# A change to a kernel

A Trainium2 kernel in raw Bass. Each change is traced through the code before it is run; then its result is given, and at the end why.

## The inputs

From the reference program:

~~~python
kernel_name = 'mk_decoder_preln_d1_seqx_r4_8a4c88'
~~~

The reference program's inputs, by name, type and shape:

~~~text
x: float32 [4, 1024, 256]
ctx_1024: float32 [4, 154, 256]
L0_attn_W_in: float32 [256, 1024]
L0_attn_conv_w: float32 [512, 4]
L0_attn_conv_b: float32 [512]
L0_attn_W_x: float32 [512, 32]
L0_attn_W_dt: float32 [512, 512]
L0_attn_b_dt: float32 [512]
L0_attn_A_log: float32 [512, 16]
L0_attn_D: float32 [512]
L0_attn_W_out: float32 [512, 256]
L0_xattn_hW: float32 [256, 256]
L0_xattn_hb: float32 [256]
L0_xattn_cW: float32 [256, 256]
L0_xattn_cb: float32 [256]
L0_xattn_qW: float32 [256, 256]
L0_xattn_qb: float32 [256]
L0_xattn_kW: float32 [256, 256]
L0_xattn_kb: float32 [256]
L0_xattn_vW: float32 [256, 256]
L0_xattn_vb: float32 [256]
L0_xattn_oW: float32 [256, 256]
L0_xattn_ob: float32 [256]
L0_ffn_norm_weight: float32 [256]
L0_ffn_gate_weight: bfloat16 [8, 256]
L0_ffn_gate_bias: bfloat16 [8]
L0_ffn_mlp1_weight: bfloat16 [8, 512, 256]
L0_ffn_mlp1_bias: bfloat16 [8, 512]
L0_ffn_mlp2_weight: bfloat16 [8, 256, 256]
L0_ffn_mlp2_bias: bfloat16 [8, 256]
~~~

## The kernel

This version passes the check below. Parts that the changes do not touch are left out, as marked.

~~~python
from contextlib import ExitStack
import concourse.bass as bass
from concourse import mybir
F32 = mybir.dt.float32
BF16 = mybir.dt.bfloat16
U32 = mybir.dt.uint32
ACT = mybir.ActivationFunctionType
ALU = mybir.AluOpType
AX_X = mybir.AxisListType.X
P = 128
HALF = 512
EPS = 1e-5
# ... lines 13 to 15 left out
def decoder_layer(nc, t, out):
    B, S, D = t["x"].shape
    DI = t["W_dt"].shape[0]
    N = t["A_log"].shape[1]
    KTAPS = t["conv_w"].shape[1]
    PAD = KTAPS - 1
    E = t["gate_wT"].shape[1]
    I = t["mlp2_wT"].shape[1]
    LK = t["ctxT"].shape[1] // B
    DK, CT, TT = D // P, DI // P, S // P
    NH = S // HALF
    TH = TT // NH
    KEYS = LK // 2
# ... lines 29 to 38 left out
    with ExitStack() as ctx:
# ... lines 40 to 56 left out
        norm_w = sb("norm_w", [P, D])
# ... lines 58 to 64 left out
        minus_half = sb("minus_half", [P, TT])
        iota = sb("iota", [P, 1, E])
        shift = sb("shift", [P, 3])
        xt = sb("xt", [P, TT, D])
        xnT = sb("xnT", [P, DK, S])
# ... lines 70 to 76 left out
        xn_a = stage[:, :, D:2 * D]
        xn_c = stage[:, :, 0:D]
        xc16 = sb("xc16", [P, TT, D], BF16)
# ... lines 80 to 83 left out
        ve = sb("ve", [P, TT])
        rstd = sb("rstd", [P, TT])
        ssq = sb("ssq", [P, TT])
        mx = sb("mx", [P, TT])
        negm = sb("negm", [P, TT])
        rsum = sb("rsum", [P, TT])
# ... lines 90 to 99 left out
        TANH_AT = 8192
        NORM_AT = TANH_AT - 8 * TT
        stats = work[:, NORM_AT:NORM_AT + 6 * TT].rearrange("p (a n) -> p a n", n=6)
        mv = work[:, NORM_AT + 6 * TT:TANH_AT].rearrange("p (a n) -> p a n", n=2)
        assert 6912 + S <= NORM_AT
        tanh = work[:, TANH_AT:TANH_AT + 2 * S].rearrange("p (r t) -> p r t", r=2)
        xcT = dt[:, 0:DK, :]
        probs = work[:, 0:TT * LK].rearrange("p (a k) -> p a k", a=TT)
        probsT = work[:, 2048:4096].rearrange("p (k t) -> p k t", k=2)
        square = work[:, 4096:5120].bitcast(BF16).rearrange("p (a d) -> p a d", a=TT)
        nf = work[:, 5120:6144].bitcast(BF16).rearrange("p (a d) -> p a d", a=TT)
# ... lines 111 to 148 left out
        ps = ctx.enter_context(nc.psum_tensor("ps", [P, 8, HALF], F32))
# ... lines 150 to 163 left out
        x_in = [sem("x_in0"), sem("x_in1")]
# ... lines 165 to 174 left out
        ve_ready = [sem(f"ve_ready{n}") for n in range(4)]
        rstd_ready = [sem(f"rstd_ready{n}") for n in range(4)]
        xn_a_ready = sem("xn_a_ready")
        xn_c_ready = sem("xn_c_ready")
        mm_ready = sem("mm_ready")
        act_freed = sem("act_freed")
        dve_freed = sem("dve_freed")
# ... lines 182 to 203 left out
        mix_taken = sem("mix_taken")
        out_ready = sem("out_ready")
        gate_tanh = sem("gate_tanh")
        gated = [sem("gated_low"), sem("gated_high")]
        negm_ready = sem("negm_ready")
        exp_probs = sem("exp_probs")
        probs_ready = sem("probs_ready")
        x16_ready = sem("x16_ready")
        ssq_ready = sem("ssq_ready")
        nf_ready = sem("nf_ready")
        gap_ready = sem("gap_ready")
        gap_exp = sem("gap_exp")
# ... lines 216 to 249 stand in the diff
                return ps[:, self.banks[self.jobs.index(job)], :]
            def wait_mm(self, eng, job):
                eng.wait_ge(mm_ready, self.before[0] + self.jobs.index(job) + 1)
            def wait_taken(self, eng, job):
                by_dve = job in self.taken[1]
                eng.wait_ge(dve_freed if by_dve else act_freed,
                            self.before[1 + by_dve] + self.taken[by_dve].index(job) + 1)
            def wait_bank(self, eng, job):
                i = self.jobs.index(job)
                same = [n for n in range(i) if self.banks[n] == self.banks[i]]
                if same:
                    self.wait_taken(eng, self.jobs[same[-1]])
            def wait_all_taken(self, eng):
                for by_dve, freed in enumerate((act_freed, dve_freed)):
                    if self.taken[by_dve]:
                        self.wait_taken(eng, self.taken[by_dve][-1])
# ... lines 266 to 316 left out
        def _(sp):
# ... lines 318 to 328 left out
            for dst, name in ((w_x, "W_x"), (w_dt, "W_dt"), (w_out, "W_out")):
                sp.dma_start(dst[:, :, :], t[name].rearrange("(k p) n -> p k n", p=P)).then_inc(w_early, 16)
# ... lines 331 to 340 left out
            sp.dma_start(norm_w[:, :], t["norm_w"].partition_broadcast(P)).then_inc(w_late, 16)
# ... lines 342 to 344 left out
            sp.dma_start(vod.rearrange("(b p) f -> p b f", p=KEYS),
                         vo_all.rearrange("p (b f) -> p b f", b=B)).then_inc(fold_stored, 16)
# ... lines 347 to 349 left out
            def phases(ph):
                r, b = ph.c_row, ph.a_row
                if r is not None and b is not None:
                    ph.wait_mm(sp, ("Y", CT - 1, NH - 1))
                    sp.sem_inc(passed, 1)
                    load_x(b, xn_a, x_in)
                if r is not None:
                    ph.wait_taken(sp, ("V", TT - 1, 0))
                    sp.dma_start(x2d[bass.ds(r * S, S), :].rearrange("(a p) d -> p a d", p=P),
                                 xt[:, :, :]).then_inc(x2_stored, 16)
                if b is not None:
# ... lines 361 to 364 left out
                    sp.dma_start(rows[0:1, 0:LK], k_rowd[bass.ds(b, 1), :]).then_inc(kv_loaded, 16)
                    ph.wait_taken(sp, ("B", 0, NH - 1))
                    sp.dma_start(bd[bass.ds(b * N, N), :], bc_sb[0:N, :]).then_inc(b_stored, 16)
                if r is not None:
                    wait_apart(sp, x2_stored, r * 16 + 16)
                    wait_apart(sp, x16_ready, r * TT + TT)
                    if b is not None:
                        load_x(b, xt, [xt_loaded, xt_loaded])
                    ph.wait_taken(sp, ("CT", 0, NH - 1))
# ... lines 374 to 377 left out
            def loop(b, bp):
# ... lines 379 to 389 left out
                for hf in range(2):
                    with sp.Fori(0, ITS) as it:
                        for par in range(2):
# ... lines 393 to 399 left out
                            if bp is not None:
                                wait_apart(sp, aw_ready, state(bp, hf, it, par) * 2 + 2)
                                sp.dma_start(wbc[:, par:par + 1, :],
                                             combd[bass.ds(bp * E + it * 2 + par, 1),
                                                   hf * HALF:(hf + 1) * HALF].partition_broadcast(P)
# ... lines 405 to 411 left out
            sp.wait_ge(out_stored, B * 2 * 16 + STORE_CREDIT)
        @block.gpsimd
        def _(pool):
            pool.sem_inc(dbu_ready, DBU_CREDIT)
            pool.sem_inc(aw_ready, AW_CREDIT)
            for i, value in enumerate((-LIMIT, ALPHA / 2 * LIMIT, 2 * LIMIT)):
                pool.memset(shift[:, i:i + 1], value).then_inc(shift_set, 1)
            pool.memset(ident[:, :], 0.0).then_inc(consts, 1)
            pool.memset(ones, 1.0).then_inc(consts, 1)
            pool.memset(minus_half[:, :], -0.5).then_inc(consts, 1)
            pool.iota(iota[:, 0, :], [[1, E]], base=0, channel_multiplier=0,
                      allow_small_or_imprecise_dtypes=True).then_inc(consts, 1)
            pool.wait_ge(consts, 1)
            pool.affine_select(out=ident[:, :], in_=ident[:, :], compare_op=ALU.not_equal, fill=1.0, base=0,
# ... lines 426 to 434 stand in the diff
                    for c in halves:
                        for d in range(CT // 2):
                            ph.wait_taken(pool, ("Y", d, c))
                            cols = slice(c * HALF, (c + 1) * HALF)
# ... lines 439 to 455 stand in the diff
                        ph.wait_taken(pool, job)
                        cols = slice(c * HALF, (c + 1) * HALF)
                        pool.tensor_tensor(dtu[:, d, cols], dt[:, d, cols], xc[:, d, cols],
                                           ALU.mult).then_inc(dtu_ready, 1)
            def loop(b, bp):
                def weigh(hf, it, par, c):
                    s = unit(bp, hf, it, par, c)
# ... lines 463 to 466 left out
                    pool.tensor_tensor(ex_a[:, c, :], ex_l[:, c, :], wbc[:, 1 - par, :],
                                       ALU.mult).then_inc(aw_ready, 1)
                def body(hf, it, par, c, first):
                    if b is not None:
                        pool.wait_ge(b_loaded[c], state(b, hf, it, par) * 16 + 16)
                        pool.wait_ge(dtu_ready, b * CT * NH + CT * NH)
                        for d in range(CT):
                            pool.wait_ge(scan_done, unit(b, hf, it, par, c) * CT + d + 1)
                            pool.tensor_tensor(dbu[:, d, :], dtu[:, d, c * HALF:(c + 1) * HALF],
                                               b_bc[:, c, :], ALU.mult).then_inc(dbu_ready, 1)
# ... lines 477 to 488 left out
        def _(act):
            act.sem_inc(g_ready, 1)
            act.sem_inc(l_ready, 1)
            for dst, name in ((qwT, "qWT"), (cwT, "cWT"), (kwT, "kWT"), (vwT, "vWT"), (owT, "oWT")):
                act.dma_start(dst, t[name].rearrange("(k p) f -> p k f", p=P)).then_inc(w_fold, 16)
# ... lines 494 to 501 left out
            def scale_weights():
                act.wait_ge(w_early, 4 * 16)
                act.activation(a_neg[:, :], a_log, ACT.Exp).then_inc(act_scaled, 1)
                act.wait_ge(act_scaled, 1)
                act.activation(a_neg[:, :], a_neg[:, :], ACT.Copy, scale=-1.0).then_inc(act_scaled, 1)
                act.activation(w_out[:, :, :], w_out[:, :, :], ACT.Copy, scale=0.5).then_inc(act_scaled, 1)
            def keep_folded(first, last_one):
                act.wait_ge(w_fold, (FOLD_LOADS + 1) * 16)
                for i in range(first, min(last_one, len(fold_jobs))):
# ... lines 511 to 517 left out
                    elif what in "ckv":
                        dst = {"c": cT, "k": kT, "v": vT}[what]
                        last = act.activation(dst[:, k, keys], bank[:, 0:KCH], ACT.Identity,
                                              bias=fbias[:, 1 + "ckv".index(what), k:k + 1])
                    elif what == "KQ":
                        last = act.activation(kq_all[:, c * (B // 2):(c + 1) * (B // 2), k, :],
                                              bank[:, 0:KCH].rearrange("p (b f) -> p b f", b=B // 2), ACT.Copy)
                    elif what == "KROW":
                        last = act.activation(k_row[:, keys], bank[0:1, 0:KCH], ACT.Copy)
                    elif what == "WQO":
                        last = act.activation(w_qo[:, k, :], bank[:, 0:D], ACT.Copy)
                    elif what == "OROW":
                        last = act.activation(o_row[0:1, :], bank[0:1, 0:D], ACT.Copy)
                    else:
                        last = act.activation(vo_all[:, k * D:(k + 1) * D], bank[0:KEYS, 0:D], ACT.Copy)
                    last.then_inc(fold_kept, 1)
            def phases(ph):
                r, b = ph.c_row, ph.a_row
                def conv_in(d):
                    for c in halves:
                        ph.wait_mm(act, ("X", d, c))
                        act.activation(xp[:, d % 2, PAD + c * HALF:PAD + (c + 1) * HALF],
                                       ph.bank(("X", d, c)), ACT.Copy).then_inc(act_freed, 1)
                def silu_tanh(d):
                    act.wait_ge(conv_done, b * CT * KTAPS + (d + 1) * KTAPS)
                    act.activation(tanh[:, d % 2, :], xc[:, d, :], ACT.Tanh).then_inc(tanh_done, 1)
                def soft_exps(batch):
                    for i in batch:
                        act.wait_ge(cap_ready, b * CT * NH + i + 1)
                        act.activation(soft[:, i, :], soft[:, i, :], ACT.Exp).then_inc(soft_exp, 1)
                def soft_logs(batch):
# ... lines 549 to 586 stand in the diff
                            keep_folded((d - 2) * 8, (d - 1) * 8)
                        silu_tanh(d)
                    if r is None:
                        keep_folded(16, len(fold_jobs))
                        scale_weights()
                        act.wait_ge(fold_stored, 3 * 16)
                    for c in halves:
                        ph.wait_mm(act, ("B", 0, c))
                        act.activation(bc_sb[:, c * HALF:(c + 1) * HALF], ph.bank(("B", 0, c))[0:2 * N, :], ACT.Copy
                                       ).then_inc(act_freed, 1)
                if r is not None:
                    for a in range(TT):
                        act.wait_ge(x16_ready, r * TT + a + 1)
                        act.activation(square[:, a, :], xc16[:, a, :], ACT.Square, accum_out=ssq[:, a:a + 1]
                                       ).then_inc(ssq_ready, 1)
# ... lines 602 to 608 stand in the diff
                                       ).then_inc(act_freed, 1)
                if b is not None:
                    soft_exps(range(2, 3))
                if r is not None:
                    act.wait_ge(gap_ready, r + 1)
                    act.activation(tw[:, 1, :], tw[:, 0, :], ACT.Exp).then_inc(gap_exp, 1)
                if b is not None:
                    soft_exps(range(3, 5))
                if r is not None:
                    for c in halves:
                        ph.wait_mm(act, ("CT", 0, c))
                        act.activation(rows[32:32 + E, c * HALF:(c + 1) * HALF], ph.bank(("CT", 0, c))[0:E, :],
                                       ACT.Copy).then_inc(act_freed, 1)
                if b is not None:
                    soft_exps(range(5, BATCH))
                    soft_logs(range(BATCH))
                    soft_exps(range(BATCH, CT * NH))
                    soft_logs(range(BATCH, CT * NH))
                ph.wait_all_taken(act)
            def loop(b, bp):
# ... lines 629 to 631 left out
                def body(hf, it, par, c):
                    def decay(d):
                        wait_apart(act, scan_done, unit(b, hf, it, par, c) * CT + d + 3)
                        act.activation(ps[:, d % 2, :], dt[:, d, c * HALF:(c + 1) * HALF], ACT.Exp,
                                       scale=a_neg[:, bass.ds(it * 2 + (d * N + hf * (N // 2) + par), 1)]
                                       ).then_inc(exp_ready, 1)
                    def gate_in():
                        wait_apart(act, a_ready, s - 1 + A_CREDIT)
                        wait_apart(act, p1_ready, s * 2 + 1)
                        act.activation(ex_g[:, c, :], ps[:, 4, :], ACT.Relu, scale=-1.0,
                                       bias=bias1[:, bass.ds(col, 1)]).then_inc(g_ready, 1)
                    def linear_in():
                        wait_apart(act, aw_ready, s - 1 + AW_CREDIT)
                        wait_apart(act, p1_ready, s * 2 + 2)
                        act.activation(ex_l[:, c, :], ps[:, 5, :], ACT.Relu, scale=-1.0,
                                       bias=bias1[:, bass.ds(col + 2, 1)]).then_inc(l_ready, 1)
                    def gate_tanh_():
                        wait_apart(act, g_ready, s + 2)
                        act.activation(ex_t[:, c, :], ex_g[:, c, :], ACT.Tanh, scale=-ALPHA / 2,
                                       bias=shift[:, 1:2]).then_inc(t_ready, 1)
# ... lines 652 to 655 left out
                    def linear():
                        wait_apart(act, l_ready, s + 2)
                        act.activation(ex_l[:, c, :], ex_l[:, c, :], ACT.Relu, scale=-1.0,
                                       bias=shift[:, 2:3]).then_inc(lin_ready, 1)
# ... lines 660 to 675 left out
                            step()
                for hf in range(2):
                    with act.Fori(0, ITS) as it:
                        for par in range(2):
                            for c in halves:
                                body(hf, it, par, c)
            over_rows(act, phases, loop)
# ... lines 683 to 689 stand in the diff
                links[kind] += 1
                ins.then_inc(chain[kind], 1)
                wait_apart(dve, chain[kind], row * per_row + n)
            dve.sem_inc(scan_done, SCAN_CREDIT)
# ... lines 694 to 712 stand in the diff
                r, b = ph.c_row, ph.a_row
                def convolve(d):
                    ph.wait_mm(dve, ("X", d, NH - 1))
                    ph.wait_taken(dve, ("X", d, NH - 1))
                    if d == 0:
                        dve.wait_ge(pad_ready, b + 1)
                    v, base = xc[:, d, :], b * CT * KTAPS + d * KTAPS
                    dve.tensor_scalar(v, xp[:, d % 2, 0:S], conv_w[:, d, 0:1], chan[:, 0, d:d + 1],
                                      ALU.mult, ALU.add).then_inc(conv_done, 1)
                    for k in range(1, KTAPS):
                        dve.wait_ge(conv_done, base + k)
                        dve.scalar_tensor_tensor(v, xp[:, d % 2, k:k + S], conv_w[:, d, k:k + 1], v,
                                                 ALU.mult, ALU.add).then_inc(conv_done, 1)
                def silu(d):
                    dve.wait_ge(tanh_done, b * CT + d + 1)
                    dve.scalar_tensor_tensor(xc[:, d, :], tanh[:, d % 2, :], 1.0, xc[:, d, :],
                                             ALU.add, ALU.mult).then_inc(xc_ready, 1)
                def cap(i):
                    ph.wait_mm(dve, steps[i])
                    dve.tensor_scalar(soft[:, i, :], ph.bank(steps[i]), chan[:, 1, i // NH:i // NH + 1], STEP_CAP,
                                      ALU.add, ALU.min).then_inc(cap_ready, 1)
                def step(i):
                    _, d, c = steps[i]
                    dve.wait_ge(soft_ready, b * CT * NH + i + 1)
# ... lines 737 to 753 stand in the diff
                        for d in range(CT // 2, CT):
                            ph.wait_taken(dve, ("Y", d, c))
# ... lines 756 to 771 stand in the diff
                        dve.tensor_scalar(conv_w[:, :, :], conv_w[:, :, :], 0.5, None, ALU.mult
                                          ).then_inc(dve_scaled, 1)
                        dve.tensor_scalar(chan[:, 0, :], chan[:, 0, :], 0.5, None, ALU.mult).then_inc(dve_scaled, 1)
                        dve.wait_ge(dve_scaled, 2)
                    for d in (0, 1):
                        convolve(d)
# ... lines 778 to 792 stand in the diff
                        link(ph, "c", dve.reciprocal(rinv[:, tiles], rsum[:, tiles]))
                        for a in range(TT)[tiles]:
                            dve.tensor_scalar(probs[:, a, :], probs[:, a, :], rinv[:, a:a + 1], None, ALU.mult
                                              ).then_inc(probs_ready, 1)
                if b is not None:
                    for d in (2, 3):
                        convolve(d)
# ... lines 800 to 812 stand in the diff
                        dve.tensor_scalar(w2[:, :], w2_raw, -0.5, None, ALU.mult).then_inc(dve_scaled, 1)
                        dve.tensor_copy(bias2[32:32 + E, :], bias2_raw[32:32 + E, :]).then_inc(dve_scaled, 1)
                        dve.tensor_scalar(bias1[:, :], bias1_raw[:, :], -1.0, LIMIT, ALU.mult, ALU.add
                                          ).then_inc(dve_scaled, 1)
                        dve.wait_ge(dve_scaled, 5)
                        dve.wait_ge(fold_stored, 3 * 16)
                    ph.wait_mm(dve, ("C", 0, 0))
                    dve.tensor_copy(c_tok[:, :, :],
# ... lines 821 to 832 stand in the diff
                if r is not None:
                    route(ph)
                if b is not None:
                    for i in range(3, BATCH):
                        cap(i)
                    for i in range(CT * NH):
                        if BATCH <= i + 2 < CT * NH:
                            cap(i + 2)
                        step(i)
                    for job in steps[BATCH:]:
                        _, d, c = job
                        ph.wait_taken(dve, job)
                        dve.tensor_tensor(dtu[:, d, c * HALF:(c + 1) * HALF], dt[:, d, c * HALF:(c + 1) * HALF],
                                          xc[:, d, c * HALF:(c + 1) * HALF], ALU.mult).then_inc(dtu_ready, 1)
                    wait_apart(dve, y_zeroed, b + 1)
            def route(ph):
                r = ph.c_row
                ph.wait_mm(dve, ("G", 0, 0))
                dve.tensor_tensor(lg16[:, :, :], ph.bank(("G", 0, 0))[:, 0:TT * E].rearrange("p (a e) -> p a e", e=E),
                                  gate_b[:, :, :].broadcast_to([P, TT, E]), ALU.add).then_inc(dve_freed, 1)
                ph.wait_taken(dve, ("G", 0, 0))
                link(ph, "c", dve.tensor_copy(lg[:, :, :], lg16[:, :, :]))
                for a in range(TT):
                    ins = dve.max(m8[:, a, :], lg[:, a, :])
                link(ph, "c", ins)
                dve.tensor_tensor(tw[:, 0, :], m8[:, :, 1], m8[:, :, 0], ALU.subtract).then_inc(gap_ready, 1)
                for a in range(TT):
                    ins = dve.max_index(i8[:, a, :], m8[:, a, :], lg[:, a, :])
                link(ph, "c", ins)
                link(ph, "c", dve.tensor_copy(i8f[:, :, :], i8[:, :, :]))
                for n in range(2):
                    ins = dve.tensor_tensor(eq[:, n, :, :], iota[:, :, :].broadcast_to([P, TT, E]),
# ... lines 865 to 870 left out
                for n in range(2):
                    ins = dve.tensor_tensor(eq[:, n, :, :], eq[:, n, :, :],
# ... lines 873 to 875 left out
                dve.tensor_tensor(comb[:, :, :], eq[:, 0, :, :], eq[:, 1, :, :], ALU.add).then_inc(comb_ready, 1)
            def loop(b, bp):
                def accumulate(hf, it, par, c, a):
# ... lines 879 to 881 left out
                    dve.wait_ge(hT_ready, u * TH + a + 1)
                    dve.scalar_tensor_tensor(stage[:, ta, :], ps[:, 2 + a % 2, :], c_tok[:, ta, bass.ds(n, 1)],
                                             stage[:, ta, :], ALU.mult, ALU.add).then_inc(hT_used, 1)
                def finalize(hf, part):
# ... lines 886 to 892 left out
                    elif part == 1:
                        dve.tensor_copy(mix[:, last_half], ps[:, 7, :]).then_inc(mix_taken, 1)
                    elif part == 2:
                        dve.wait_ge(mix_taken, bp * 2 + hf + 2)
                        dve.tensor_tensor(mix[:, :], mix[:, :], flat16, ALU.add).then_inc(mix_added, 1)
# ... lines 898 to 903 left out
                def body(hf, it, par, c, first):
# ... lines 905 to 908 left out
                    for d in range(CT):
                        if b is not None:
# ... lines 911 to 913 left out
                            dve.tensor_tensor_scan(h[:, c, d, :], ps[:, d % 2, :], dbu[:, d, :], start,
                                                   ALU.mult, ALU.add).then_inc(scan_done, 1)
                        if bp is not None and d == CT - 1:
# ... lines 917 to 924 left out
                            dve.scalar_tensor_tensor(ex_t[:, c, :], ex_t[:, c, :], 1.0, ex_g[:, c, :],
                                                     ALU.add, ALU.mult).then_inc(u_ready, 1)
# ... lines 927 to 930 left out
                    if bp is not None:
                        wait_apart(dve, lin_ready, s + 1)
                        dve.wait_ge(u_ready, s + 1)
                        dve.scalar_tensor_tensor(ex_l[:, c, :], ex_l[:, c, :],
                                                 1.0 - LIMIT if b is not None else 1.0 + LIMIT, ex_t[:, c, :],
                                                 ALU.add, ALU.mult).then_inc(a_ready, 1)
# ... lines 937 to 951 left out
        def _(pe):
            pe.sem_inc(p2_ready, P2_CREDIT)
            def fold(ph):
                pe.wait_ge(w_fold, (FOLD_LOADS + 1) * 16)
                pe.wait_ge(consts, 6)
                for i, (what, k, c) in enumerate(fold_jobs):
                    bank = ps[:, (FOLD_BANK + i) % 8, :]
                    cols = slice(k * P, (k + 1) * P)
# ... lines 960 to 964 left out
                    if i < 8:
                        ph.wait_taken(pe, ph.jobs[FOLD_BANK + i - 8])
                    if need:
                        pe.wait_ge(fold_kept, need)
                    pairs = {"WQH": lambda: [(qwT[:, q, cols], hwb[:, q, :]) for q in range(DK)],
# ... lines 970 to 976 left out
                             "VO": lambda: [(vT[:, q, k * KEYS:(k + 1) * KEYS], owT[:, q, :]) for q in range(DK)]
                                   + [(ones[0:1, 0:KEYS], o_row[0:1, :])]}[what]()
                    for n, (left, right) in enumerate(pairs):
                        dst = bank[0:left.shape[1], 0:right.shape[1]]
                        mm = pe.matmul(dst, left, right, start=(n == 0), stop=(n == len(pairs) - 1))
                    mm.then_inc(fold_ready, 1)
            def product(bank, pairs):
                for n, (left, right) in enumerate(pairs):
                    mm = pe.matmul(bank, left, right, start=(n == 0), stop=(n == len(pairs) - 1))
                return mm
            def transposes(ph, job, src, idn):
                _, k, c = job
                ph.wait_bank(pe, job)
                for a in range(TH):
                    mm = pe.transpose(ph.bank(job)[:, a * P:(a + 1) * P], src[:, c * TH + a, k * P:(k + 1) * P],
                                      idn[:, :])
                mm.then_inc(mm_ready, 1)
            def phases(ph):
                r, b = ph.c_row, ph.a_row
                if r is None:
                    pe.wait_ge(consts, 6)
                for job in ph.jobs:
                    {"Z": job_z, "Y": job_y, "O": job_o, "T": job_t, "X": job_x, "T2": job_t2, "Q": job_q,
                     "PT": job_pt, "V": job_v, "B": job_b, "C": job_c, "S": job_s, "N": job_n, "G": job_g,
                     "CT": job_ct}[job[0]](ph, r, b, job)
                ph.wait_all_taken(pe)
            def job_z(ph, r, b, job):
# ... lines 1004 to 1015 stand in the diff
                ph.wait_bank(pe, job)
                if a == 0:
                    pe.wait_ge(act_scaled, 3)
                for count in gated:
                    pe.wait_ge(count, r * CT + (a // TH + 1) * (CT // 2))
                product(ph.bank(job)[:, 0:D], [(xc[:, d, a * P:(a + 1) * P], w_out[:, d, :])
                                               for d in range(CT)]).then_inc(mm_ready, 1)
            def job_t(ph, r, b, job):
                pe.wait_ge(xn_a_ready, b * TT + (job[2] + 1) * TH)
                transposes(ph, job, xn_a, ident)
            def job_x(ph, r, b, job):
                _, d, c = job
# ... lines 1028 to 1030 left out
                ph.wait_taken(pe, ("T", DK - 1, c))
                product(ph.bank(job), [(w_in[:, k, d * P:(d + 1) * P], xnT[:, k, c * HALF:(c + 1) * HALF])
                                       for k in range(DK)]).then_inc(mm_ready, 1)
            def job_t2(ph, r, b, job):
                pe.wait_ge(xn_c_ready, r * TT + (job[2] + 1) * TH)
                transposes(ph, job, xn_c, ident)
            def job_q(ph, r, b, job):
# ... lines 1038 to 1040 left out
                ph.wait_taken(pe, ("T2", DK - 1, a // TH))
                dst = ph.bank(job)[:, 0:LK]
                for k in range(DK):
                    pe.matmul(dst, xcT[:, k, a * P:(a + 1) * P], kq[:, k, :], start=(k == 0), stop=False)
                pe.matmul(dst, ones[0:1, :], rows[0:1, 0:LK], start=False, stop=True).then_inc(mm_ready, 1)
            def job_pt(ph, r, b, job):
                _, k, c = job
                pe.wait_ge(probs_ready, r * TT + (c + 1) * TH)
# ... lines 1049 to 1053 left out
            def job_v(ph, r, b, job):
                a = job[1]
                ph.wait_bank(pe, job)
                ph.wait_taken(pe, ("PT", 1, a // TH))
                tok = slice(a * P, (a + 1) * P)
                dst = ph.bank(job)[:, 0:D]
# ... lines 1060 to 1075 left out
            def job_c(ph, r, b, job):
                ph.wait_bank(pe, job)
                ph.wait_taken(pe, ("B", 0, NH - 1))
# ... lines 1079 to 1083 left out
            def job_s(ph, r, b, job):
                _, d, c = job
# ... lines 1086 to 1088 left out
            def job_n(ph, r, b, job):
                _, k, c = job
                pe.wait_ge(nf_ready, r * TT + (c + 1) * TH)
# ... lines 1092 to 1097 left out
            def job_g(ph, r, b, job):
                pe.wait_ge(w_late, 7 * 16)
                ph.wait_bank(pe, job)
                ph.wait_taken(pe, ("N", DK - 1, NH - 1))
# ... lines 1102 to 1112 left out
            def loop(b, bp):
                if bp is not None:
                    pe.wait_ge(dve_scaled, 5)
                def transpose_states(u, c, tiles):
                    for a in tiles:
                        pe.wait_ge(hT_used, u * TH + a + 1)
# ... lines 1119 to 1122 left out
                def bias_product(hf):
                    pe.wait_ge(mix_taken, bp * 2 + hf + 1)
# ... lines 1125 to 1135 left out
                def body(hf, it, par, c, first):
                    if bp is not None:
                        s = unit(bp, hf, it, par, c)
                        wcol = (it * 2 + par) * (DK * 2 * I) + c * P
                        for g, taken in ((0, g_ready), (1, l_ready)):
                            pe.wait_ge(taken, s + 1)
# ... lines 1142 to 1174 left out
    E, I2, D = v[ffn + "mlp1_weight"].shape
# ... lines 1176 to 1198 left out
~~~

## The check

Each version is built for the chip and then run in the instruction-level simulator with its race detector on. The run must end, and the outputs must be finite and agree with the reference within bounds. A version can fail by a data race, a semaphore race, a deadlock, NaN or inf, wrong values, a read of memory that it has not written, or a refusal by the build. The simulator fills memory that was never written with NaN and refuses most reads of bytes that still belong to an earlier tile. The race detector takes semaphore waits and drains, with what follows from them, as order. Queue order serves between TensorE's matmuls and transposes, except in the row-tile case below; on another engine it does not order a compute instruction's write after an earlier compute instruction's read, whatever the distance. It also counts as data races, when nothing orders them, two engines on one PSUM bank and 32-partition quadrant, reads included; two matmuls from different row tiles of one tiling mode into one bank and quadrant; and two Pool instructions in which different Q7 cores both read or both write the same 16 partitions, the cores being counted from each operand's start partition. A wait on an engine's compute instruction covers its earlier compute instructions. Most reads of SBUF or PSUM bytes last written under another tensor's name are refused, padding included.

## Change 1, to the kernel above

~~~diff
--- before.py
+++ after.py
@@ -216,34 +216,39 @@
         comb_ready = sem("comb_ready")
         mix_added = sem("mix_added")
         halves = range(NH)
-        by_half = [(k, c) for c in halves for k in range(DK)]
         def x_jobs(tiles):
             return [("X", d, c) for d in tiles for c in halves]
         steps = [("S", i // NH, i % NH) for i in range(CT * NH)]
         BATCH = CT * NH - 3
-        all_jobs = ([("Z", d, c) for c in halves for d in range(CT)] +
-                    [("Y", d, c) for c in halves for d in range(CT)] +
-                    [("O", a, 0) for a in range(TT)] +
-                    [("T", k, c) for k, c in by_half] + x_jobs((0, 1)) +
-                    [("T2", k, c) for k, c in by_half] + x_jobs((2, 3)) +
-                    [("Q", a, 0) for a in range(TT)] +
-                    [("PT", k, c) for k, c in by_half] +
-                    [("V", a, 0) for a in range(TT)] +
-                    [("B", 0, c) for c in halves] + [("C", 0, 0)] + steps[0:2] +
-                    [("N", k, c) for k, c in by_half] + steps[2:3] + [("G", 0, 0)] + steps[3:5] +
-                    [("CT", 0, c) for c in halves] + steps[5:])
+        def tiles_of(kind, c):
+            if kind in ("O", "Q", "V"):
+                return [(kind, c * TH + a, 0) for a in range(TH)]
+            return [(kind, k, c) for k in range(CT if kind in ("Z", "Y") else DK)]
+        def both(kind):
+            return tiles_of(kind, 0) + tiles_of(kind, 1)
+        head = [job for c in halves for kind in ("Z", "Y") for job in tiles_of(kind, c)] + both("O")
+        tail = ([("B", 0, c) for c in halves] + [("C", 0, 0)] + steps[0:2] + both("N") + steps[2:3] +
+                [("G", 0, 0)] + steps[3:5] + [("CT", 0, c) for c in halves] + steps[5:])
+        all_jobs = (head + both("T") + x_jobs((0, 1)) + both("T2") + x_jobs((2, 3)) + both("Q") + both("PT") +
+                    both("V") + tail)
+        alone_jobs = (head + [job for c in halves for kind in ("T2", "Q") for job in tiles_of(kind, c)] +
+                      [job for c in halves for kind in ("PT", "V") for job in tiles_of(kind, c)] + tail)
         late_banks = {**{job: i for i, job in enumerate(steps[0:6])}, steps[6]: 7, steps[7]: 6,
-                      **{("N", k, c): 6 + k for k, c in by_half}, ("G", 0, 0): 6, ("CT", 0, 0): 7, ("CT", 0, 1): 6}
+                      **{("N", k, c): 6 + k for c in halves for k in range(DK)}, ("G", 0, 0): 6, ("CT", 0, 0): 7, ("CT", 0, 1): 6}
         kinds_a = ("T", "X", "B", "C", "S")
-        act_kinds = (("T",), ("X", 0), ("X", 1), ("T2",), ("X", 2), ("X", 3), ("Q",), ("PT",), ("B",), ("N",), ("CT",))
-        dve_kinds = (("Z",), ("Y",), ("O",), ("V",), ("C",), ("G",), ("S",))
+        act_late = both("PT") + [("B", 0, c) for c in halves] + both("N") + [("CT", 0, c) for c in halves]
+        act_order = both("T") + x_jobs((0, 1)) + both("T2") + x_jobs((2, 3)) + both("Q") + act_late
+        act_alone = [job for c in halves for kind in ("T2", "Q") for job in tiles_of(kind, c)] + act_late
+        dve_order = ([job for c in halves for kind in ("Z", "Y") for job in tiles_of(kind, c)] + both("O") +
+                     both("V") + [("C", 0, 0), ("G", 0, 0)] + steps)
         class Phase:
             def __init__(self, c_row, a_row, with_c, with_a, before):
                 self.c_row, self.a_row, self.before = c_row, a_row, before
-                self.jobs = [j for j in all_jobs if (with_a if j[0] in kinds_a else with_c)]
+                self.jobs = [j for j in (all_jobs if with_a else alone_jobs)
+                             if (with_a if j[0] in kinds_a else with_c)]
                 self.banks = [late_banks.get(j, i % 8) for i, j in enumerate(self.jobs)]
-                self.taken = [[j for kind in kinds for j in self.jobs if j[0:len(kind)] == kind]
-                              for kinds in (act_kinds, dve_kinds)]
+                self.taken = [[j for j in order if j in self.jobs]
+                              for order in (act_order if with_a else act_alone, dve_order)]
             def total(self):
                 return [len(self.jobs), len(self.taken[0]), len(self.taken[1])]
             def bank(self, job):
@@ -426,9 +431,11 @@
                                pattern=[[-1, P]], channel_multiplier=1).then_inc(consts, 1)
             pool.wait_ge(consts, 5)
             pool.tensor_copy(ident16[:, :], ident[:, :]).then_inc(consts, 1)
-            def norm_scale(n, row):
-                pool.wait_ge(ve_ready[n], row + 1)
-                pool.tensor_tensor(rstd[:, :], ve[:, :], minus_half[:, :], ALU.pow).then_inc(rstd_ready[n], 1)
+            def norm_scale(n, row, c):
+                tiles = slice(c * TH, (c + 1) * TH)
+                pool.wait_ge(ve_ready[n], row * NH + c + 1)
+                pool.tensor_tensor(rstd[:, tiles], ve[:, tiles], minus_half[:, tiles], ALU.pow
+                                   ).then_inc(rstd_ready[n], 1)
             def phases(ph):
                 r, b = ph.c_row, ph.a_row
                 if r is not None:
@@ -439,17 +446,20 @@
                             pool.tensor_tensor(xc[:, d, cols], xc[:, d, cols], dt[:, d, cols],
                                                ALU.mult).then_inc(gated[0], 1)
                 if b is not None:
-                    norm_scale(0, b)
+                    for c in halves:
+                        norm_scale(0, b, c)
                     pool.memset(xp[:, :, 0:PAD], 0.0).then_inc(pad_ready, 1)
                 if r is not None:
-                    norm_scale(1, r)
+                    for c in halves:
+                        norm_scale(1, r, c)
                 if b is not None:
                     ph.wait_mm(pool, ("T2" if r is not None else "T", DK - 1, NH - 1))
                     pool.sem_inc(passed, 1)
                     pool.memset(stage[:, :, :], 0.0).then_inc(y_zeroed, 1)
                 if r is not None:
-                    norm_scale(2, r)
-                    norm_scale(3, r)
+                    for n in (2, 3):
+                        for c in halves:
+                            norm_scale(n, r, c)
                 if b is not None:
                     for job in steps[0:BATCH]:
                         _, d, c = job
@@ -549,38 +559,48 @@
                     for i in batch:
                         act.wait_ge(soft_exp, b * CT * NH + i + 1)
                         act.activation(soft[:, i, :], soft[:, i, :], ACT.Ln, bias=1.0).then_inc(soft_ready, 1)
-                if r is not None:
-                    for i, (_, d, c) in enumerate(ph.jobs[0:CT * NH]):
-                        job = ("Z", d, c)
+                def keep_normed(kind, dst, c):
+                    for job in tiles_of(kind, c):
                         ph.wait_mm(act, job)
-                        act.activation(dt[:, d, c * HALF:(c + 1) * HALF], ph.bank(job), ACT.Tanh, scale=0.5
-                                       ).then_inc(gate_tanh, 1)
-                if b is not None:
-                    for k, c in by_half:
-                        ph.wait_mm(act, ("T", k, c))
-                        act.activation(xnT[:, k, c * HALF:(c + 1) * HALF], ph.bank(("T", k, c)), ACT.Copy
+                        act.activation(dst[:, job[1], c * HALF:(c + 1) * HALF], ph.bank(job), ACT.Copy
                                        ).then_inc(act_freed, 1)
+                def score_exps(c):
+                    act.wait_ge(negm_ready, r * NH + c + 1)
+                    for job in tiles_of("Q", c):
+                        a = job[1]
+                        act.activation(probs[:, a, :], ph.bank(job)[:, 0:LK], ACT.Exp,
+                                       scale=float(D) ** -0.5, bias=negm[:, a:a + 1], accum_out=rsum[:, a:a + 1]
+                                       ).then_inc(act_freed, 1)
+                if r is not None:
+                    for c in halves:
+                        for job in tiles_of("Z", c):
+                            d = job[1]
+                            ph.wait_mm(act, job)
+                            act.activation(dt[:, d, c * HALF:(c + 1) * HALF], ph.bank(job), ACT.Tanh, scale=0.5
+                                           ).then_inc(gate_tanh, 1)
+                if b is not None:
+                    for c in halves:
+                        keep_normed("T", xnT, c)
                     conv_in(0)
                     conv_in(1)
                 if r is not None:
-                    for k, c in by_half:
-                        ph.wait_mm(act, ("T2", k, c))
-                        act.activation(xcT[:, k, c * HALF:(c + 1) * HALF], ph.bank(("T2", k, c)), ACT.Copy
-                                       ).then_inc(act_freed, 1)
+                    for c in halves:
+                        keep_normed("T2", xcT, c)
+                        if b is None:
+                            score_exps(c)
                 if b is not None:
                     for d in (0, 1):
                         silu_tanh(d)
                         conv_in(d + 2)
                 if r is not None:
-                    for a in range(TT):
-                        act.wait_ge(negm_ready, r * NH + a // TH + 1)
-                        act.activation(probs[:, a, :], ph.bank(("Q", a, 0))[:, 0:LK], ACT.Exp,
-                                       scale=float(D) ** -0.5, bias=negm[:, a:a + 1], accum_out=rsum[:, a:a + 1]
-                                       ).then_inc(act_freed, 1)
-                    for k, c in by_half:
-                        ph.wait_mm(act, ("PT", k, c))
-                        act.activation(probsT[0:KEYS, k, c * HALF:(c + 1) * HALF],
-                                       ph.bank(("PT", k, c))[0:KEYS, :], ACT.Copy).then_inc(act_freed, 1)
+                    if b is not None:
+                        for c in halves:
+                            score_exps(c)
+                    for c in halves:
+                        for job in tiles_of("PT", c):
+                            ph.wait_mm(act, job)
+                            act.activation(probsT[0:KEYS, job[1], c * HALF:(c + 1) * HALF],
+                                           ph.bank(job)[0:KEYS, :], ACT.Copy).then_inc(act_freed, 1)
                 if b is not None:
                     for d in (2, 3):
                         if r is None:
@@ -602,7 +622,7 @@
                 if b is not None:
                     soft_exps(range(2))
                 if r is not None:
-                    for k, c in by_half:
+                    for _, k, c in both("N"):
                         ph.wait_mm(act, ("N", k, c))
                         act.activation(nfT[:, k, c * HALF:(c + 1) * HALF],
                                        ph.bank(("N", k, c)).bitcast(BF16)[:, 0:HALF], ACT.Copy
@@ -683,7 +703,7 @@
         @block.vector
         def _(dve):
             links = {"a": 0, "c": 0}
-            LINKS_A, LINKS_C = 2, 17
+            LINKS_A, LINKS_C = 4, 21
             def link(ph, kind, ins):
                 row, per_row = (ph.a_row, LINKS_A) if kind == "a" else (ph.c_row, LINKS_C)
                 n = links[kind] % per_row + 1
@@ -694,19 +714,22 @@
             dve.sem_inc(hT_used, HT_CREDIT)
             dve.sem_inc(a_ready, A_CREDIT)
             dve.sem_inc(mix_taken, 1)
-            def norm(ph, n, src, dst, done):
+            def norm_stats(ph, n, src, c):
                 kind, row = ("a", ph.a_row) if n == 0 else ("c", ph.c_row)
-                for a in range(TT):
-                    if n == 0 and a % TH == 0:
-                        dve.wait_ge(x_in[a // TH], row * 16 + 16)
+                tiles = range(c * TH, (c + 1) * TH)
+                if n == 0:
+                    dve.wait_ge(x_in[c], row * 16 + 16)
+                for a in tiles:
                     ins = dve.bn_stats(stats[:, a, :], src[:, a, :])
                 link(ph, kind, ins)
-                for a in range(TT):
+                for a in tiles:
                     ins = dve.bn_aggr(mv[:, a, :], stats[:, a, :])
                 link(ph, kind, ins)
-                dve.tensor_scalar(ve[:, :], mv[:, :, 1], EPS, None, ALU.add).then_inc(ve_ready[n], 1)
-                dve.wait_ge(rstd_ready[n], row + 1)
-                for a in range(TT):
+                dve.tensor_scalar(ve[:, c * TH:(c + 1) * TH], mv[:, c * TH:(c + 1) * TH, 1], EPS, None, ALU.add
+                                  ).then_inc(ve_ready[n], 1)
+            def norm_apply(ph, n, src, dst, done, c):
+                dve.wait_ge(rstd_ready[n], (ph.a_row if n == 0 else ph.c_row) * NH + c + 1)
+                for a in range(c * TH, (c + 1) * TH):
                     dve.tensor_scalar(dst[:, a, :], src[:, a, :], mv[:, a, 0:1], rstd[:, a:a + 1],
                                       ALU.subtract, ALU.mult).then_inc(done, 1)
             def phases(ph):
@@ -737,17 +760,40 @@
                     dve.scalar_tensor_tensor(dt[:, d, c * HALF:(c + 1) * HALF], ph.bank(steps[i]),
                                              chan[:, 1, d:d + 1], soft[:, i, :],
                                              ALU.add, ALU.max).then_inc(dve_freed, 1)
-                if r is not None:
-                    for c in halves:
+                def add_to_stream(kind, c):
+                    for job in tiles_of(kind, c):
+                        a = job[1]
+                        ph.wait_mm(dve, job)
+                        dve.tensor_tensor(xt[:, a, :], xt[:, a, :], ph.bank(job)[:, 0:D], ALU.add
+                                          ).then_inc(dve_freed, 1)
+                    ph.wait_taken(dve, tiles_of(kind, c)[-1])
+                def score_max(c):
+                    tiles = slice(c * TH, (c + 1) * TH)
+                    for job in tiles_of("Q", c):
+                        ph.wait_mm(dve, job)
+                        ins = dve.reduce_max(mx[:, job[1]:job[1] + 1], ph.bank(job)[:, 0:LK], AX_X)
+                    link(ph, "c", ins)
+                    dve.tensor_scalar(negm[:, tiles], mx[:, tiles], -(float(D) ** -0.5), None, ALU.mult
+                                      ).then_inc(negm_ready, 1)
+                def mean_square(c):
+                    tiles = slice(c * TH, (c + 1) * TH)
+                    dve.wait_ge(ssq_ready, r * TT + (c + 1) * TH)
+                    dve.tensor_scalar(ve[:, tiles], ssq[:, tiles], 1.0 / D, EPS, ALU.mult, ALU.add
+                                      ).then_inc(ve_ready[3], 1)
+                def expert_input(c):
+                    dve.wait_ge(rstd_ready[3], r * NH + c + 1)
+                    for a in range(c * TH, (c + 1) * TH):
+                        dve.scalar_tensor_tensor(nf[:, a, :], xc16[:, a, :], rstd[:, a:a + 1], norm_w[:, :],
+                                                 ALU.mult, ALU.mult).then_inc(nf_ready, 1)
+                if r is not None:
+                    for c in halves:
+                        cols = slice(c * HALF, (c + 1) * HALF)
                         for d in range(CT):
-                            cols = slice(c * HALF, (c + 1) * HALF)
                             dve.wait_ge(gate_tanh, r * CT * NH + c * CT + d + 1)
                             dve.scalar_tensor_tensor(dt[:, d, cols], dt[:, d, cols], 1.0, ph.bank(("Z", d, c)),
                                                      ALU.add, ALU.mult).then_inc(dve_freed, 1)
-                    for c in halves:
                         for d in range(CT):
                             job = ("Y", d, c)
-                            cols = slice(c * HALF, (c + 1) * HALF)
                             ph.wait_mm(dve, job)
                             dve.scalar_tensor_tensor(xc[:, d, cols], xc[:, d, cols], chan[:, 2, d:d + 1],
                                                      ph.bank(job), ALU.mult, ALU.add).then_inc(dve_freed, 1)
@@ -756,16 +802,20 @@
                             dve.tensor_tensor(xc[:, d, cols], xc[:, d, cols], dt[:, d, cols],
                                               ALU.mult).then_inc(gated[1], 1)
                 if b is not None:
-                    norm(ph, 0, xn_a, xn_a, xn_a_ready)
+                    for c in halves:
+                        norm_stats(ph, 0, xn_a, c)
+                    for c in halves:
+                        norm_apply(ph, 0, xn_a, xn_a, xn_a_ready, c)
                 if r is not None:
                     dve.wait_ge(xt_loaded, r * 32 + 32)
-                    for a in range(TT):
-                        job = ("O", a, 0)
-                        ph.wait_mm(dve, job)
-                        dve.tensor_tensor(xt[:, a, :], xt[:, a, :], ph.bank(job)[:, 0:D], ALU.add
-                                          ).then_inc(dve_freed, 1)
-                    ph.wait_taken(dve, ("O", TT - 1, 0))
-                    norm(ph, 1, xt, xn_c, xn_c_ready)
+                    add_to_stream("O", 0)
+                    norm_stats(ph, 1, xt, 0)
+                    add_to_stream("O", 1)
+                    norm_apply(ph, 1, xt, xn_c, xn_c_ready, 0)
+                    norm_stats(ph, 1, xt, 1)
+                    if b is None:
+                        score_max(0)
+                    norm_apply(ph, 1, xt, xn_c, xn_c_ready, 1)
                 if b is not None:
                     if r is None:
                         dve.wait_ge(w_first, 5 * 16)
@@ -778,15 +828,8 @@
                     for d in (0, 1):
                         silu(d)
                 if r is not None:
-                    for c in halves:
-                        tiles = slice(c * TH, (c + 1) * TH)
-                        for a in range(TT)[tiles]:
-                            job = ("Q", a, 0)
-                            ph.wait_mm(dve, job)
-                            ins = dve.reduce_max(mx[:, a:a + 1], ph.bank(job)[:, 0:LK], AX_X)
-                        link(ph, "c", ins)
-                        dve.tensor_scalar(negm[:, tiles], mx[:, tiles], -(float(D) ** -0.5), None, ALU.mult
-                                          ).then_inc(negm_ready, 1)
+                    for c in halves if b is not None else (1,):
+                        score_max(c)
                     for c in halves:
                         tiles = slice(c * TH, (c + 1) * TH)
                         ph.wait_taken(dve, ("Q", c * TH + TH - 1, 0))
@@ -800,13 +843,13 @@
                     for d in (2, 3):
                         silu(d)
                 if r is not None:
-                    for a in range(TT):
-                        job = ("V", a, 0)
-                        ph.wait_mm(dve, job)
-                        dve.tensor_tensor(xt[:, a, :], xt[:, a, :], ph.bank(job)[:, 0:D], ALU.add
-                                          ).then_inc(dve_freed, 1)
-                    ph.wait_taken(dve, ("V", TT - 1, 0))
-                    norm(ph, 2, xt, xc16, x16_ready)
+                    add_to_stream("V", 0)
+                    norm_stats(ph, 2, xt, 0)
+                    add_to_stream("V", 1)
+                    norm_apply(ph, 2, xt, xc16, x16_ready, 0)
+                    norm_stats(ph, 2, xt, 1)
+                    norm_apply(ph, 2, xt, xc16, x16_ready, 1)
+                    mean_square(0)
                 if b is not None:
                     if r is None:
                         dve.wait_ge(w_late, 7 * 16)
@@ -821,12 +864,9 @@
                                     ph.bank(("C", 0, 0)).rearrange("p (a n) -> p a n", n=2 * N)[:, 0:TT, N:2 * N]
                                     ).then_inc(dve_freed, 1)
                 if r is not None:
-                    dve.wait_ge(ssq_ready, r * TT + TT)
-                    dve.tensor_scalar(ve[:, :], ssq[:, :], 1.0 / D, EPS, ALU.mult, ALU.add).then_inc(ve_ready[3], 1)
-                    dve.wait_ge(rstd_ready[3], r + 1)
-                    for a in range(TT):
-                        dve.scalar_tensor_tensor(nf[:, a, :], xc16[:, a, :], rstd[:, a:a + 1], norm_w[:, :],
-                                                 ALU.mult, ALU.mult).then_inc(nf_ready, 1)
+                    mean_square(1)
+                    for c in halves:
+                        expert_input(c)
                 if b is not None:
                     for i in range(3):
                         cap(i)
@@ -1004,12 +1044,11 @@
                 _, d, c = job
                 if (d, c) == (2, 0):
                     pe.wait_ge(hT_used, unit(r, 1, ITS - 1, 1, 1) * TH + TH + HT_CREDIT)
-                if (d, c) == (2, 1):
-                    pe.wait_ge(mix_taken, r * 2 + 1)
                 product(ph.bank(job), [(w_in[:, k, DI + d * P:DI + (d + 1) * P], xnT[:, k, c * HALF:(c + 1) * HALF])
                                        for k in range(DK)]).then_inc(mm_ready, 1)
             def job_y(ph, r, b, job):
-                _, d, c = job
+                if job == ("Y", 2, 0):
+                    pe.wait_ge(mix_taken, r * 2 + 1)
                 transposes(ph, job, stage, ident)
             def job_o(ph, r, b, job):
                 a = job[1]
~~~

### Trace

1. The diff, in order.
 (a) Job lists: the head becomes Z, Y of half 0, then Z, Y of half 1, then O. `alone_jobs` is added for a phase without an a row; `taken` comes from explicit orders.
 (b) Pool `norm_scale` works per half: `ve`, `rstd`, `ve_ready`, `rstd_ready`.
 (c) ACT: helpers `keep_normed`, `score_exps`; exps follow T2 per half in the alone phase.
 (d) DVE `LINKS_A`, `LINKS_C` become 4 and 21; `norm` is split into `norm_stats` and `norm_apply`.
 (e) DVE phases: Z and Y interleave by half; `add_to_stream`, `score_max`, `mean_square`, `expert_input`.
 (f) PE: `job_z` loses its `mix_taken` wait, and `job_y` gains it at ("Y", 2, 0).

2. Sizes. `both` uses halves 0 and 1, and `late_banks` places N at 6 + k. `conv_in(d + 2)` for d in (0, 1) and `x_jobs((2, 3))` give CT = 4; banks 6 and 7 for N fit DK = 2. `steps[6]` and `steps[7]` agree with CT * NH = 8, so NH = 2.

3. Banks of the head. `self.banks = [late_banks.get(j, i % 8) ...]`. With r set, the jobs start with the head. Before: Z(0..3, 0) at i = 0..3, Z(0..3, 1) at i = 4..7, so the eight Z jobs had eight distinct banks; Y began at i = 8. After: Z(d,0) at i = 0..3, banks 0..3; Y(d,0) at i = 4..7, banks 4..7; Z(d,1) at i = 8..11, banks 0..3; Y(d,1) at i = 12..15, banks 4..7. Z(0,1) therefore reuses the bank of Z(0,0), which no Z job did before.

4. Moved `mix_taken` wait. The old guard stood on Z(2,1), i = 6, bank 6. Now bank 6 first goes to Y(2,0), i = 6, and `if job == ("Y", 2, 0): pe.wait_ge(mix_taken, r * 2 + 1)` stands there. The printed `ps[:, 7, :]` read in `finalize` increments `mix_taken`. The guard on banks 6 and 7 moved with the bank. Z(2,0) keeps `hT_used`, and Y's reads of `stage` come after it on PE. This place closes.

5. Does anything hold Z(0,1) back until Z(0,0) has been read? The reads of bank 0 are ACT's `act.activation(dt[...], ph.bank(job), ACT.Tanh, scale=0.5).then_inc(gate_tanh, 1)` and DVE's `scalar_tensor_tensor(dt, dt, 1.0, ph.bank(("Z", d, c)), ...)` with `dve_freed`. The whole of `job_z` is printed: the wait on `hT_used` for (2, 0), then `product(...)`. `product` has matmuls only. There is no `ph.wait_bank(pe, job)` in `job_z`; with distinct banks none was needed.

6. Could the jobs between supply the order? By hand for r = 0: Z(0,0), Z(1,0), then Z(2,0) after `hT_used` (loop work by DVE, before this phase's DVE code), then Z(3,0). Y(0,0): `transposes` calls `wait_bank`; i = 4, bank 4, `same` is empty, so no wait. Y(1,0) likewise; Y(2,0) waits `mix_taken` for 1, a loop count; Y(3,0) no wait. Then Z(0,1) with `start=True` writes bank 0. None of these waits names `gate_tanh`, `dve_freed` or `act_freed` of this phase. Neither `hT_used` nor `mix_taken` is incremented after the Z reads, so neither implies them.

7. The later members: Z(1,1), Z(2,1), Z(3,1) hit banks 1, 2, 3 the same way. Z(2,1)'s former `mix_taken` wait would not have covered this either. Y(0,1), i = 12, does call `wait_bank`: `same` = [4], so it waits for Y(0,0) on `dve_freed`; by then the four Z jobs have been issued. The Trainium skill's PSUM page states that TensorE writing and ScalarE or VectorE reading one bank and quadrant at once is a collision, which the chip does not arbitrate. ACT's tanh waits only on `mm_ready`, so it can run beside Z(0,1), and DVE's read of Z(0,0) comes later still. All 128 partitions are covered, so all quadrants meet.

8. Are the counters consistent, so that no hang comes earlier? DVE's order is Z c0, Y c0, Z c1, Y c1, and `dve_order` lists the same. `gate_tanh` uses r * 8 + c * 4 + d + 1, and ACT walks halves then d. PE runs the head without needing anything that follows it. Pool's `wait_taken("Y", d, c)` uses the same list. No cycle appears.

9. Links. Kind "a": two links per half, 4. Kind "c": n = 1 and n = 2 now give 8 in place of 4, and scores stay at 2, so 17 + 4 = 21. The constants agree.

10. Norm halves. `ve_ready[n]` and `rstd_ready[n]` each get two increments per row, waited at row * 2 + c + 1. `ve` and `rstd` slices are disjoint per half. DVE writes `ve` for n = 3 only after `ssq_ready`, which follows the n = 2 results, hence Pool's earlier read. These close.

11. Alone phase. DVE's `score_max(0)` waits for Q of half 0, which needs T2 of half 0, taken by ACT after `norm_apply` of half 0. T2 of half 1 comes behind Q of half 0 on PE, and `norm_apply` of half 1 follows `score_max(0)`. ACT's order T2, Q, T2, Q equals `act_alone`. No cycle.

12. Weighing. Steps 5 to 7 give an unordered TensorE overwrite of banks 0..3 against the ACT and DVE reads of Z half 0. It is absent from the wait graph on every schedule and is met in the first phase with a c row, row 0. Wrong values could follow from the same fault, but the detector reports the missing order first. The forecast is a data race on PSUM.

Verdict before the run: it fails with a data race (chance of passing: 4 in 100).

### Result

The version failed with a data race.

~~~text
PsumBankConflict: PSUM bank conflict (core 0): PE WRITE(ps) and the earlier Activation READ(ps) both use PSUM bank 0, partitions 0-31, and nothing orders them: the earlier instruction is Activation instruction #212 and engine PE is only synchronized with Activation instructions through #211.
Prior Instruction I-2260 : ACT Activation wait:S[mm_ready]>=R[Activation_tmp_2257] out=[dt.float32@dt_set:[[4096, 128], [1, 512]]] in=[dt.float32@ps_set:[[4096, 128], [1, 512]], 0, 0.5, 0] func=ActivationFunctionType.Tanh  update:S[gate_tanh]++1
Current Instruction I-7399 :  PE Matmult out=[dt.float32@ps_set:[[4096, 128], [1, 512]]] in=[dt.float32@xnT_set+512:[[2048, 128], [1, 512]], dt.float32@w_in_set+512:[[2048, 128], [1, 128]]] start_tensor_calc=True stop_tensor_calc=False tile_size=(128, 128) tile_position=(0, 0) 
~~~

## Trying a fix

Step 5 found this fault: job_z has no wait_bank. The message's Matmult I-7399, with xnT_set+512, is Z(0,1) writing bank 0; Activation I-2260, #212, is the tanh reading Z(0,0) there, while PE is synchronized only through #211. PE needs the DVE release, which follows that tanh through gate_tanh.

~~~diff
--- before.py
+++ after.py
@@ -1043,4 +1043,5 @@
             def job_z(ph, r, b, job):
                 _, d, c = job
+                ph.wait_bank(pe, job)
                 if (d, c) == (2, 0):
                     pe.wait_ge(hT_used, unit(r, 1, ITS - 1, 1, 1) * TH + TH + HT_CREDIT)
~~~

Z(d,1) now waits on dve_freed for Z(d,0); DVE raised it after waiting on gate_tanh, so both reads of banks 0 to 3 are ordered before the write. Half 0 gets no new wait. DVE and ACT reach those releases without any half 1 job, so no cycle appears, and no counter changes. The remaining risk is a second fault in the reordered norms or the alone phase; the printed waits there appear complete. Chance of passing: 88 in 100.

The patched version passed the check.

The run confirms that `wait_bank` in `job_z` removes the reported conflict and that the simulator's check meets no second fault; the patched version was not run on a chip. The patch cures the fault and keeps the change. Z(d,1) can no longer run ahead of the DVE read of Z(d,0), and the shared bank requires exactly that order. One wait at Z(0,1) for the release of Z(3,0) would also cover all four banks.

## Why change 1 failed

The rule comes from the check's text and the Trainium skill's PSUM page: TensorE may not write a bank and quadrant while ScalarE or VectorE reads it. Before the change, the Z jobs took i = 0..7 and so eight banks, which kept them apart without a `wait_bank`.

A chip would be exposed as well: it neither arbitrates nor stalls. If the two accesses overlap, it raises `PSUM_COLLISION` and the read mostly gets wrong data. Even without an overlap, a write of Z(0,1) that lands before the DVE read of Z(0,0) gives that read the wrong product.

The trace in hindsight. Steps 3 and 5 decided it; step 7 gave the collision rule.

Step 6 has two false phrases. "`mix_taken` for 1, a loop count": at r = 0 the 1 is met by the initial `dve.sem_inc(mix_taken, 1)`. "Neither `hT_used` nor `mix_taken` is incremented after the Z reads": later loops increment both; only the values waited for here precede those reads. The conclusion stands.

The message names no row, so "row 0" in step 12 is likely only. The passing run of the patched version supports the closings in steps 8 to 11 (deadlock, link counts, halves of `ve` and `rstd`, alone phase) in the simulator.

To carry over. When a job list is reordered and banks follow the job's index, recompute each bank and check that every job now reusing one is ordered after the earlier readers, by its own wait or by one that implies it, especially jobs that formerly had distinct banks.
